# A change to a kernel

A Trainium2 kernel in Tile for eight cores. Each change is traced through the code before it is run; then its result is given, and at the end why.

## The reference

~~~python
import numpy as np
import jax
import jax.numpy as jnp
def _softmax(x, axis=-1):
    return jax.nn.softmax(x, axis=axis)
def _gelu(x):
    return jax.nn.gelu(x, approximate=True)
def _silu(x):
    return jax.nn.silu(x)
def _sigmoid(x):
    return jax.nn.sigmoid(x)
def _layernorm(x, axis=-1, eps=1e-05):
    m = jnp.mean(x, axis=axis, keepdims=True)
    v = jnp.var(x, axis=axis, keepdims=True)
    return (x - m) / jnp.sqrt(v + eps)
def _scatter_add(tgt, idx, src, axis=0):
    return tgt.at[idx].add(src)
def _segment_sum(src, seg, n):
    return jax.ops.segment_sum(src, seg, n)
kernel_name = 'mk_adj_preln_d2_adj_r2_cf1188'
def setup_float32(seed: int=0):
    np.random.seed(seed)
    _w = jnp.asarray
    def _rec_inputs():
        import jax
        import jax.numpy as jnp
        _gk = jax.random.key(0)
        x = 7.22e-05 + 1 * jax.random.normal(jax.random.fold_in(_gk, 1), (2048, 512), jnp.float32)
        _w = (1.0 + jnp.arange(2048, dtype=jnp.float32)) ** (-0.5)
        _w = _w / _w.mean()
        _pij = jnp.clip(0.00195312 * _w[:, None] * _w[None, :], 0.0, 1.0)
        _a = jax.random.uniform(jax.random.fold_in(_gk, 2), (2048, 2048)) < _pij
        _a = jnp.logical_or(_a, jnp.swapaxes(_a, -1, -2))
        _a = jnp.logical_or(_a, jnp.eye(2048, dtype=bool))
        _af = _a.astype(jnp.float32)
        _d = jnp.maximum(_af.sum(-1), 1.0) ** (-0.5)
        _af = _af * _d[..., :, None] * _d[..., None, :]
        adj = _af
        return (x, adj)
    x, adj = _rec_inputs()
    def _L0_gnn_setup():
        import jax, jax.numpy as jnp
        import numpy as np
        N = 4096
        D = 512
        def adjacent_mat(adj):
            adj = adj + jnp.eye(adj.shape[0], dtype=adj.dtype)
            deg = jnp.sum(adj, axis=1)
            dinv = jnp.where(deg > 0, deg ** (-0.5), 0.0).astype(adj.dtype)
            return dinv[:, None] * adj * dinv[None, :]
        key = jax.random.key(0)
        k1, k2 = jax.random.split(key)
        x = jax.random.normal(k1, (N, D), dtype=jnp.float32)
        Coefficient2 = 1e-08 * jnp.ones((N, N), dtype=jnp.float32)
        A = jax.random.uniform(k2, (N, N), dtype=jnp.float32)
        return {'x': x, 'Coefficient2': Coefficient2, 'A': A}
    _L0_gnn_all = _L0_gnn_setup()
    _L0_gnn_in = {k: v for k, v in _L0_gnn_all.items() if k in ()}
    del _L0_gnn_all
    def _L1_gnn_setup():
        import jax, jax.numpy as jnp
        import numpy as np
        ALPHA = 0.2
        NEG = -9000000000000000.0
        N, NFEAT, NHID, NHEADS = (2048, 512, 64, 8)
        EMB = NHID * NHEADS
        key = jax.random.key(0)
        ks = jax.random.split(key, 16)
        x = jax.random.normal(ks[0], (N, NFEAT), dtype=jnp.float32)
        adj = (jax.random.uniform(ks[1], (N, N)) < 0.01).astype(jnp.float32)
        adj = jnp.maximum(adj, jnp.eye(N, dtype=jnp.float32))
        s = 0.05
        W = jax.random.normal(ks[2], (NHEADS, NFEAT, NHID), dtype=jnp.float32) * s
        a1 = jax.random.normal(ks[3], (NHEADS, NHID), dtype=jnp.float32) * s
        a2 = jax.random.normal(ks[4], (NHEADS, NHID), dtype=jnp.float32) * s
        W1 = jax.random.normal(ks[5], (EMB // 2, EMB), dtype=jnp.float32) * s
        b1 = jnp.zeros((EMB // 2,), dtype=jnp.float32)
        W2 = jax.random.normal(ks[6], (NFEAT // 4, EMB // 2), dtype=jnp.float32) * s
        b2 = jnp.zeros((NFEAT // 4,), dtype=jnp.float32)
        W3 = jax.random.normal(ks[7], (NFEAT // 2, NFEAT // 4), dtype=jnp.float32) * s
        b3 = jnp.zeros((NFEAT // 2,), dtype=jnp.float32)
        W4 = jax.random.normal(ks[8], (NFEAT, NFEAT // 2), dtype=jnp.float32) * s
        b4 = jnp.zeros((NFEAT,), dtype=jnp.float32)
        return {'x': x, 'adj': adj, 'W': W, 'a1': a1, 'a2': a2, 'W1': W1, 'b1': b1, 'W2': W2, 'b2': b2, 'W3': W3, 'b3': b3, 'W4': W4, 'b4': b4}
    _L1_gnn_all = _L1_gnn_setup()
    _L1_gnn_in = {k: v for k, v in _L1_gnn_all.items() if k in ('W', 'a1', 'a2', 'W1', 'b1', 'W2', 'b2', 'W3', 'b3', 'W4', 'b4')}
    del _L1_gnn_all
    return {'x': x, 'adj': adj, 'L1_gnn_W': _L1_gnn_in['W'], 'L1_gnn_a1': _L1_gnn_in['a1'], 'L1_gnn_a2': _L1_gnn_in['a2'], 'L1_gnn_W1': _L1_gnn_in['W1'], 'L1_gnn_b1': _L1_gnn_in['b1'], 'L1_gnn_W2': _L1_gnn_in['W2'], 'L1_gnn_b2': _L1_gnn_in['b2'], 'L1_gnn_W3': _L1_gnn_in['W3'], 'L1_gnn_b3': _L1_gnn_in['b3'], 'L1_gnn_W4': _L1_gnn_in['W4'], 'L1_gnn_b4': _L1_gnn_in['b4']}
def reference_float32(x, adj, L1_gnn_W, L1_gnn_a1, L1_gnn_a2, L1_gnn_W1, L1_gnn_b1, L1_gnn_W2, L1_gnn_b2, L1_gnn_W3, L1_gnn_b3, L1_gnn_W4, L1_gnn_b4):
    import jax
    import jax.numpy as jnp
    def _L0_gnn_ref(x, Coefficient2, A):
        import jax, jax.numpy as jnp
        import numpy as np
        N = 4096
        D = 512
        def adjacent_mat(adj):
            adj = adj + jnp.eye(adj.shape[0], dtype=adj.dtype)
            deg = jnp.sum(adj, axis=1)
            dinv = jnp.where(deg > 0, deg ** (-0.5), 0.0).astype(adj.dtype)
            return dinv[:, None] * adj * dinv[None, :]
        A_c = jax.lax.stop_gradient(A)
        adj = adjacent_mat((A_c + A_c.T) * 0.5)
        y = Coefficient2 @ adj
        y = y @ x
        return y
    def _L1_gnn_ref(x, adj, W, a1, a2, W1, b1, W2, b2, W3, b3, W4, b4):
        import jax, jax.numpy as jnp
        import numpy as np
        ALPHA = 0.2
        NEG = -9000000000000000.0
        N, NFEAT, NHID, NHEADS = (2048, 512, 64, 8)
        EMB = NHID * NHEADS
        Wh = jnp.einsum('nf,hfd->hnd', x, W)
        e_src = jnp.einsum('hnd,hd->hn', Wh, a1)
        e_dst = jnp.einsum('hnd,hd->hn', Wh, a2)
        e = jax.nn.leaky_relu(e_src[:, :, None] + e_dst[:, None, :], ALPHA)
        e = jnp.where(adj[None] > 0, e, NEG)
        att = jax.nn.softmax(e, axis=-1)
        h = jnp.einsum('hnm,hmd->hnd', att, Wh)
        h = jax.nn.elu(h)
        enc = jnp.transpose(h, (1, 0, 2)).reshape(x.shape[0], -1)
        out = jax.nn.relu(enc @ W1.T + b1)
        out = jax.nn.relu(out @ W2.T + b2)
        out = jax.nn.relu(out @ W3.T + b3)
        out = out @ W4.T + b4
        return out
    h = jnp.maximum(_layernorm(x, axis=-1), 0.0)
    x = x + _L0_gnn_ref(h, adj, adj)
    h = jnp.maximum(_layernorm(x, axis=-1), 0.0)
    x = x + _L1_gnn_ref(h, adj, L1_gnn_W, L1_gnn_a1, L1_gnn_a2, L1_gnn_W1, L1_gnn_b1, L1_gnn_W2, L1_gnn_b2, L1_gnn_W3, L1_gnn_b3, L1_gnn_W4, L1_gnn_b4)
    return x
_drawn_inputs = setup_float32
def setup_float32(seed=0):
    import zlib
    import numpy as np
    out = dict(_drawn_inputs(seed))
    spreads = {'L1_gnn_b1': (0.0, 0.73),
     'L1_gnn_b2': (0.0, 0.377),
     'L1_gnn_b3': (0.0, 0.1),
     'L1_gnn_b4': (0.0, 0.1)}
    factors = {'L1_gnn_a1': 8.0, 'L1_gnn_a2': 8.0}
    for name, (base, spread) in spreads.items():
        noise = np.random.default_rng([zlib.crc32(name.encode()), seed]).standard_normal(out[name].shape)
        drawn = base * np.exp(spread * noise) if base else spread * noise
        out[name] = jnp.asarray(drawn.astype(out[name].dtype))
    for name, factor in factors.items():
        out[name] = (out[name] * factor).astype(out[name].dtype)
    return out
def setup_inputs():
    return {k: jnp.asarray(v).astype(jnp.bfloat16) for k, v in setup_float32(0).items()}
def reference(**inputs):
    out = reference_float32(**{k: v.astype(jnp.float32) for k, v in inputs.items()})
    return jax.tree.map(lambda v: v.astype(jnp.bfloat16), out)
~~~

## The kernel

This version passes the check below.

~~~python
import contextlib
from concourse.libnrt import PhysicalAddress, get_dma_mask_from_physical, logical_to_physical_core_id
from concourse import mybir
import concourse.bass as bass
BF = mybir.dt.bfloat16
F32 = mybir.dt.float32
ALU = mybir.AluOpType
AF = mybir.ActivationFunctionType
AX = mybir.AxisListType
GROUPS = [list(range(8))]
SPLIT = [(9, 12, 7)] * 3 + [(8, 12, 6), (8, 12, 5), (8, 12, 5)] + [(9, 12, 6)] * 2
KA, KB, KC = 8, 13, 12
I32 = mybir.dt.int32
BIG = 1e30
LIMIT = 60.0
NWARM = 11
def input_shard_spec():
    return {}
def kernel(tc, ins, outs):
    nc = tc.nc
    V, A, P, T = nc.vector, nc.scalar, nc.gpsimd, nc.tensor
    x, adj = ins["x"], ins["adj"]
    out = outs[0]
    A.preload_act_table_set("natural_log_exp_and_others")
    def gather(dst, src, i):
        inc = cc.remote_dma_broadcast_einops(dst, src, remote_sem=cc.sems[i], repeat="R p f -> S p R f")
        cc.wait_inc(cc.sems[i], inc, acquire=[dst])
    with contextlib.ExitStack() as es:
        sb = es.enter_context(tc.sbuf_pool(name="sb", bufs=1))
        pt = es.enter_context(tc.psum_pool(name="pt", bufs=2))
        pm = es.enter_context(tc.psum_pool(name="pm", bufs=3))
        pa = es.enter_context(tc.psum_pool(name="pa", bufs=3))
        ident = sb.tile([128, 128], BF, name="ident")
        onesf = sb.tile([128, 128], BF, name="onesf")
        P.memset(onesf[:], 1.0)
        P.affine_select(ident[:], onesf[:], pattern=[[-1, 128]], compare_op=ALU.is_equal, fill=0.0,
                        base=0, channel_multiplier=1)
        stat = sb.tile([128, 8, 4], F32, name="stat")
        zf0 = sb.tile([128, 4096], BF, name="zf0")
        zf1 = sb.tile([128, 4096], BF, name="zf1")
        zf1c = [zf1[:, c * 2048:(c + 1) * 2048].rearrange("p (r f) -> p r f", r=8) for c in range(2)]
        zf0c = [zf0[:, c * 2048:(c + 1) * 2048].rearrange("p (r f) -> p r f", r=8) for c in range(2)]
        dall = sb.tile([128, 8, 16], F32, name="dall")
        wst = [sb.tile([128, 8, 3, 2, 66], BF, name=f"wst{j}") for j in range(4)]
        cl = sb.tile([128, 8, 128], BF, name="cl")
        P.memset(cl[:], 0.0)
        P.memset(cl[0:16], 1.0)
        fin = [zf0[:].rearrange("p (r f) -> p r f", r=8), zf1[:].rearrange("p (r f) -> p r f", r=8)]
        cc = es.enter_context(tc.collective(replica_groups=GROUPS, sems=13,
                                            shared_outs=[stat[:], zf0[:], zf1[:], dall[:], cl[:], *(w[:] for w in wst)]))
        ET = mybir.EngineType
        es.enter_context(tc.manual_schedule(engines={ET.PE, ET.Activation, ET.DVE, ET.Pool}))
        zeros = sb.tile([128, 512], BF, name="zeros")
        V.memset(zeros[:], 0.0)
        brow = sb.tile([128, 2, 2, 128], BF, name="brow")
        P.memset(brow[:], 0.0)
        epst = sb.tile([128, 1], F32, name="epst")
        V.memset(epst[:], 1e-5)
        rr = sb.tile([128, 8, 256], BF, name="rr")
        V.memset(rr[:], 0.0)
        V.tensor_scalar(rr[0:8], ident[0:8, 0:8].unsqueeze(2).to_broadcast([8, 8, 256]), -1.0, None, op0=ALU.mult)
        sel = sb.tile([16, 8], BF, name="sel")
        P.tensor_tensor(sel[:], ident[0:16, 8:16], ident[0:16, 0:8], op=ALU.subtract)
        rsel = sb.tile([128, 4, 128], BF, name="rsel")
        P.memset(rsel[:], 0.0)
        P.tensor_copy(rsel[0:16], ident[0:16, 8:12].unsqueeze(2).to_broadcast([16, 4, 128]))
        r16 = sb.tile([128, 256], BF, name="r16")
        P.memset(r16[:], 0.0)
        sgn = sb.tile([16, 2], F32, name="sgn")
        P.memset(sgn[:, 0:1], -0.8)
        P.memset(sgn[0:8, 0:1], 0.0)
        identf = sb.tile([128, 128], F32, name="identf")
        P.tensor_copy(identf[:], ident[:])
        rd_ = nc.dram_tensor("rd_", (4, 256), BF)
        l0_cm = tc.sbuf_pool(name="l0", bufs=1)
        l0 = l0_cm.__enter__()
        row0 = nc.sync.partition_id() * 256
        arow = l0.tile([128, 2, 2048], BF, name="arow")
        acol = l0.tile([128, 16, 256], BF, name="acol")
        xo = sb.tile([128, 2, 512], BF, name="xo")
        xf = l0.tile([128, 16, 512], BF, name="xf")
        nc.sync.dma_start(out=xo[:], in_=x[bass.ds(row0, 256), :].rearrange("(t p) f -> p t f", p=128))
        for q in range(4):
            nc.sync.dma_start(out=arow[:, :, q * 512:(q + 1) * 512],
                              in_=adj[bass.ds(row0, 256), q * 512:(q + 1) * 512].rearrange("(t p) m -> p t m", p=128))
        for q in range(4):
            nc.sync.dma_start(out=acol[:, q * 4:(q + 1) * 4, :],
                              in_=adj[q * 512:(q + 1) * 512, bass.ds(row0, 256)].rearrange("(k p) n -> p k n", p=128))
        def load_x(lo, hi):
            nc.sync.dma_start(out=xf[:, lo:hi, :], in_=x[lo * 128:hi * 128, :].rearrange("(k p) f -> p k f", p=128))
        load_x(0, 4)
        load_x(4, 7)
        heat = pa.tile([128, 512], F32, name="heat", tag="acc")
        def warm(n):
            for _ in range(n):
                T.matmul(heat[:], lhsT=zeros[:, 0:128], rhs=zeros[:], start=True, stop=True, skip_group_check=True)
        warm(8)
        st = sb.tile([128, 2, 6], F32, name="st")
        mv = sb.tile([128, 2, 2], F32, name="mv")
        for t in range(2):
            V.bn_stats(st[:, t, :], xo[:, t, :])
            V.bn_aggr(mv[:, t, :], st[:, t, :])
        vare = sb.tile([128, 2], F32, name="vare")
        nmean = sb.tile([128, 2], F32, name="nmean")
        V.tensor_scalar(vare[:], mv[:, :, 1], 1e-5, None, op0=ALU.add)
        sqv = sb.tile([128, 2], F32, name="sqv")
        V.tensor_scalar(nmean[:], mv[:, :, 0], -1.0, None, op0=ALU.mult)
        rsum = sb.tile([128, 2, 5], F32, name="rsum")
        V.memset(rsum[:, :, 4:5], 1.0)
        junk = l0.tile([128, 2, 512], BF, name="junk")
        at = sb.tile([128, 16, 256], BF, name="at")
        sp = l0.tile([128, 16, 256], BF, name="sp")
        rs = sb.tile([128, 2], F32, name="rs")
        tps = []
        degp = pm.tile([128, 2], F32, name="degp", tag="mm")
        T.matmul(degp[:], lhsT=zeros[:, 0:128], rhs=zeros[:, 0:2], start=True, stop=False, skip_group_check=True)
        def sum_cols(q):
            for k in range(q * 4, q * 4 + 4):
                for t in range(2):
                    T.matmul(degp[:, t:t + 1], lhsT=acol[:, k, t * 128:(t + 1) * 128], rhs=onesf[:, 0:1], start=False,
                             stop=k == 15, skip_group_check=True)
        def sum_rows(q):
            A.activation(junk[:, 0, :], arow[:, 0, q * 512:(q + 1) * 512], AF.Copy, scale=0.5, accum_out=rsum[:, 0, q:q + 1])
            V.tensor_scalar(junk[:, 1, :], arow[:, 1, q * 512:(q + 1) * 512], 0.5, 0.0, op0=ALU.mult, op1=ALU.add,
                            accum_out=rsum[:, 1, q:q + 1])
        def turn(q):
            tps.append(pt.tile([128, 4, 256], BF, name="tp", tag="tp"))
            for kk in range(4):
                for t in range(2):
                    k = q * 4 + kk
                    T.transpose(tps[q][:, kk, t * 128:(t + 1) * 128], arow[:, t, k * 128:(k + 1) * 128], ident[:])
        def keep(eng, q):
            (eng.copy if eng is A else eng.tensor_copy)(at[:, q * 4:(q + 1) * 4, :], tps[q][:])
        def add_s(q):
            V.tensor_tensor(sp[:, q * 4:(q + 1) * 4, :], at[:, q * 4:(q + 1) * 4, :], acol[:, q * 4:(q + 1) * 4, :], op=ALU.add)
        sum_rows(0)
        turn(0)
        keep(A, 0)
        sum_rows(1)
        turn(1)
        keep(V, 1)
        sum_rows(2)
        sum_rows(3)
        turn(2)
        turn(3)
        for q in range(4):
            sum_cols(q)
        keep(A, 2)
        keep(V, 3)
        V.tensor_reduce(rs[:], rsum[:], axis=AX.X, op=ALU.add)
        A.activation(sqv[:], vare[:], AF.Ln)
        A.activation(sqv[:], sqv[:], AF.Exp, scale=0.5)
        add_s(0)
        add_s(1)
        warm(NWARM)
        deg = sb.tile([128, 2], F32, name="deg")
        qq_ = sb.tile([128, 2], F32, name="qq_")
        pay = sb.tile([128, 2, 2], F32, name="pay")
        dinv = sb.tile([128, 2], F32, name="dinv")
        dhal = sb.tile([128, 2], F32, name="dhal")
        V.scalar_tensor_tensor(deg[:], degp[:], 0.5, rs[:], op0=ALU.mult, op1=ALU.add)
        V.scalar_tensor_tensor(qq_[:], deg[:], 1e-30, vare[:], op0=ALU.max, op1=ALU.mult)
        add_s(2)
        A.activation(qq_[:], qq_[:], AF.Ln)
        A.activation(qq_[:], qq_[:], AF.Exp, scale=-0.5)
        V.scalar_tensor_tensor(pay[:, :, 0], deg[:], 0.0, qq_[:], op0=ALU.is_gt, op1=ALU.mult)
        V.tensor_mul(pay[:, :, 1], nmean[:], pay[:, :, 0])
        gather(stat[:], pay[:].rearrange("p t c -> p (t c)"), 0)
        for k in (7, 10, 13):
            V.tensor_copy(xf[:, k, 0:1], pay[:, 0, 0:1])
        add_s(3)
        load_x(7, 10)
        load_x(10, 13)
        load_x(13, 16)
        wsb = sb.tile([128, 4, 8, 64], BF, name="wsb")
        ab = sb.tile([128, 2, 512], BF, name="ab")
        w1 = sb.tile([128, 2, 512], BF, name="w1")
        w2 = sb.tile([128, 256], BF, name="w2")
        w3 = sb.tile([128, 2, 128], BF, name="w3")
        w4 = sb.tile([128, 4, 256], BF, name="w4")
        bb = sb.tile([128, 1], BF, name="bb")
        b4 = sb.tile([128, 512], BF, name="b4")
        for tl in (wsb[:, 0, 0, 0:1], wsb[:, 1, 0, 0:1], wsb[:, 2, 0, 0:1], wsb[:, 3, 0, 0:1], ab[:, 0, 0:1], ab[:, 1, 0:1],
                   w2[:, 0:1], w3[:, 0, 0:1]):
            P.tensor_copy(tl, pay[:, 0, 0:1])
        for i in range(2):
            nc.sync.dma_start(out=ab[:, i, :], in_=ins[f"L1_gnn_a{i + 1}"][:, :].flatten().partition_broadcast(128))
        for kt in range(4):
            nc.sync.dma_start(out=wsb[:, kt], in_=ins["L1_gnn_W"][:, kt * 128:(kt + 1) * 128, :].rearrange("h p d -> p h d"))
        nc.sync.dma_start(out=w2[:], in_=ins["L1_gnn_W2"][:, :])
        nc.sync.dma_start(out=w3[:], in_=ins["L1_gnn_W3"][:, :].rearrange("(t p) f -> p t f", p=128))
        go = l0.tile([128, 2, 512], BF, name="go")
        V.tensor_mul(dinv[:], sqv[:], pay[:, :, 0])
        V.tensor_scalar(dhal[:], dinv[:], 0.5, None, op0=ALU.mult)
        for t in range(2):
            P.tensor_scalar(go[:, t, :], xo[:, t, :], pay[:, t, 0:1], pay[:, t, 1:2], op0=ALU.mult, op1=ALU.add)
            P.tensor_scalar(go[:, t, :], go[:, t, :], 0.0, dinv[:, t:t + 1], op0=ALU.max, op1=ALU.mult)
        g = l0.tile([128, 16, 512], BF, name="g")
        for k in range(16):
            sc, bi = stat[:, k // 2, (k % 2) * 2:(k % 2) * 2 + 1], stat[:, k // 2, (k % 2) * 2 + 1:(k % 2) * 2 + 2]
            if k in (1, 3, 6, 8, 10, 12, 14):
                A.activation(g[:, k, :], xf[:, k, :], AF.Relu, bias=bi, scale=sc)
                continue
            eng = V
            eng.tensor_scalar(g[:, k, :], xf[:, k, :], sc, bi, op0=ALU.mult, op1=ALU.add)
            if k in (0, 2, 15):
                eng.tensor_scalar(g[:, k, :], g[:, k, :], 0.0, None, op0=ALU.max)
            elif k in (5, 9, 13):
                two = g[:, 4:6, :] if k == 5 else g[:, k - 2:k + 1:2, :]
                V.tensor_scalar(two, two, 0.0, None, op0=ALU.max)
        wa = sb.tile([128, 4, 2, 8], BF, name="wa")
        wt = l0.tile([128, 4, 2, 8, 64], BF, name="wt")
        waf = sb.tile([128, 4, 2, 8], F32, name="waf")
        def mul_wa(eng, i, c):
            eng.tensor_tensor(wt[:, c, i], wsb[:, c], ab[:, i, :].rearrange("p (h d) -> p h d", h=8), op=ALU.mult)
        def sum_wa(i, c):
            V.tensor_reduce(waf[:, c, i, :], wt[:, c, i], axis=AX.X, op=ALU.add)
        mask = sb.tile([128, 16, 256], BF, name="mask")
        mbias = sb.tile([128, 16 - KC, 256], BF, name="mbias")
        flip = sb.tile([128, KB - KA, 256], mybir.dt.uint16, name="flip")
        atg = at[:].rearrange("p (r t) n -> p t r n", t=2)
        zo = [l0.tile([128, 512], BF, name=f"zo{t}") for t in range(2)]
        zps = [pm.tile([128, 512], F32, name="zp", tag="mm") for t in range(2)]
        for t, k in [(t, k) for k in range(7) for t in range(2)] + [(t, k) for t in range(2) for k in range(7, 16)]:
            T.matmul(zps[t][:], lhsT=sp[:, k, t * 128:(t + 1) * 128], rhs=g[:, k, :], start=k == 0, stop=k == 15)
        mul_wa(P, 0, 0)
        for t in range(2):
            for c in range(2):
                cs = slice(c * 256, c * 256 + 256)
                V.scalar_tensor_tensor(zo[t][:, cs], zps[t][:, cs], dhal[:, t:t + 1], go[:, t, cs], op0=ALU.mult, op1=ALU.add)
                gather((zf1c if t else zf0c)[c], zo[t][:, cs], ((1, 10), (2, 12))[t][c])
            if t == 0:
                for c in range(1, 3):
                    mul_wa(P, 0, c)
                sum_wa(0, 0)
                V.tensor_scalar(flip[:], atg[:, 1, KA - 8:KB - 8], 0.0, 32768.0, op0=ALU.is_le, op1=ALU.mult)
            else:
                for tl in (w1[:, 0, 0:1], w4[:, 0, 0:1], bb[:], brow[0:1, 0, 0, 0:1], brow[0:1, 1, 0, 0:1], b4[:, 0:1]):
                    P.tensor_copy(tl, zo[1][0:tl.shape[0], 0:1])
                mul_wa(P, 0, 3)
                for c in range(4):
                    mul_wa(P, 1, c)
                nc.sync.dma_start(out=w1[:], in_=ins["L1_gnn_W1"][:, :].rearrange("(t p) f -> p t f", p=128))
                nc.sync.dma_start(out=b4[:], in_=ins["L1_gnn_b4"][:].partition_broadcast(128))
                nc.sync.dma_start(out=w4[:], in_=ins["L1_gnn_W4"][:, :].rearrange("(t p) f -> p t f", p=128))
                nc.sync.dma_start(out=bb[:], in_=ins["L1_gnn_b2"][:].rearrange("(t p) -> p t", p=128))
                nc.sync.dma_start(out=brow[0:1, 0], in_=ins["L1_gnn_b1"][:].rearrange("(x t p) -> x t p", x=1, p=128))
                nc.sync.dma_start(out=brow[0:1, 1], in_=ins["L1_gnn_b3"][:].rearrange("(x t p) -> x t p", x=1, p=128))
                sum_wa(0, 1)
                sum_wa(0, 2)
                V.tensor_scalar(mask[:].rearrange("p (t r) n -> p t r n", t=2), atg, 0.0, None, op0=ALU.is_gt)
                sum_wa(0, 3)
        V.tensor_copy(wa[:, :, 1], waf[:, :, 0])
        V.tensor_scalar(mbias[:], atg[:, 1, KC - 8:8], 0.0, -BIG, op0=ALU.is_le, op1=ALU.mult)
        for c in range(4):
            sum_wa(1, c)
        V.tensor_copy(wa[:, :, 0], waf[:, :, 1])
        bf32 = sb.tile([128, 1], F32, name="bf32")
        w1t = sb.tile([128, 4, 256], BF, name="w1t")
        w2t = sb.tile([128, 2, 128], BF, name="w2t")
        w3t = sb.tile([128, 256], BF, name="w3t")
        w4t = sb.tile([128, 2, 512], BF, name="w4t")
        tp = pt.tile([128, 4, 128], BF, name="tp2", tag="tp")
        for c in range(2):
            T.transpose(tp[:, c, :], w2[:, c * 128:(c + 1) * 128], ident[:])
            T.transpose(tp[:, 2 + c, :], w3[:, c, :], ident[:])
        A.copy(w2t[:], tp[:, 0:2, :])
        A.copy(w3t[:], tp[:, 2:4, :].rearrange("p a b -> p (a b)"))
        st2 = sb.tile([128, 2, 6], F32, name="st2")
        mv2 = sb.tile([128, 2, 2], F32, name="mv2")
        rs2 = sb.tile([128, 2], F32, name="rs2")
        nb2 = sb.tile([128, 2], F32, name="nb2")
        h2 = sb.tile([128, 2, 512], BF, name="h2")
        h2t = sb.tile([128, 4, 256], BF, name="h2t")
        yps = [pm.tile([128, 512], F32, name="yp", tag="mm") for t in range(2)]
        for t in range(2):
            T.matmul(yps[t][:], lhsT=ident[:], rhs=xo[:, t, :], start=True, stop=False, skip_group_check=True)
        for c in range(2):
            for t in range(2):
                for r in range(8):
                    T.matmul(yps[t][:, c * 256:c * 256 + 256], lhsT=at[:, r * 2, t * 128:(t + 1) * 128], rhs=zf0c[c][:, r, :],
                             start=False, stop=False, skip_group_check=True)
        for c in range(2):
            for t in range(2):
                for r in range(8):
                    T.matmul(yps[t][:, c * 256:c * 256 + 256], lhsT=at[:, r * 2 + 1, t * 128:(t + 1) * 128], rhs=zf1c[c][:, r, :],
                             start=False, stop=c == 1 and r == 7, skip_group_check=True)
        l0_cm.__exit__(None, None, None)
        at_cm = tc.sbuf_pool(name="att", bufs=1)
        ap_ = at_cm.__enter__()
        wk_cm = tc.sbuf_pool(name="wk", bufs=2)
        wk = wk_cm.__enter__()
        dpt = pm.tile([128, 288], F32, name="dp", tag="mm")
        dp = dpt[:, 0:32].rearrange("p (t h) -> p t h", t=2)
        dst = dpt[0:16, 32:288]
        wps = {}
        def make_d(t):
            for c in range(4):
                T.matmul(dp[:, t, :], lhsT=h2t[:, c, t * 128:(t + 1) * 128], rhs=wa[:, c].rearrange("p a h -> p (a h)"), start=c == 0, stop=c == 3)
        def make_w(g, t):
            if t == 0:
                wps[g] = (pm if g else pa).tile([128, 2, 2, 2, 64], F32, name="wp", tag="mm" if g else "acc")
            for j in range(2):
                for c in range(4):
                    T.matmul(wps[g][:, j, t].rearrange("p a d -> p (a d)"), lhsT=h2t[:, c, t * 128:(t + 1) * 128],
                             rhs=wsb[:, c, g * 4 + j * 2:g * 4 + j * 2 + 2].rearrange("p h d -> p (h d)"), start=c == 0, stop=c == 3)
        def ln_stats(t):
            V.bn_stats(st2[:, t, :], yps[t][:])
            V.bn_aggr(mv2[:, t, :], st2[:, t, :])
        def ln_scale(t):
            A.activation(rs2[:, t:t + 1], mv2[:, t, 1:2], AF.Ln, bias=epst[:, 0:1])
            A.activation(rs2[:, t:t + 1], rs2[:, t:t + 1], AF.Exp, scale=-0.5)
        def ln_turn(t, lo, hi, copy):
            hp = pt.tile([128, hi - lo, 128], BF, name=f"tph{hi - lo}", tag="tp")
            for c in range(lo, hi):
                T.transpose(hp[:, c - lo, :], h2[:, t, c * 128:(c + 1) * 128], ident[:])
            copy(h2t[:, lo:hi, t * 128:(t + 1) * 128], hp[:])
        w1p = pa.tile([128, 4, 256], BF, name="w1p", tag="acc")
        w4p = pa.tile([128, 2, 512], BF, name="w4p", tag="acc")
        for c in range(4):
            for t in range(2):
                T.transpose(w1p[:, c, t * 128:(t + 1) * 128], w1[:, t, c * 128:(c + 1) * 128], ident[:])
        ln_stats(0)
        V.tensor_scalar(nb2[:, 0:1], mv2[:, 0, 0:1], -1.0, None, op0=ALU.mult)
        A.activation(h2[:, 0, :], yps[0][:], AF.Relu, bias=nb2[:, 0:1])
        ln_stats(1)
        for c in range(2):
            V.tensor_scalar(h2[:, 1, c * 256:c * 256 + 256], yps[1][:, c * 256:c * 256 + 256], mv2[:, 1, 0:1], 0.0, op0=ALU.subtract, op1=ALU.max)
        ln_scale(0)
        for c in range(2):
            for t in range(4):
                T.transpose(w4p[:, c, t * 128:(t + 1) * 128], w4[:, t, c * 128:(c + 1) * 128], ident[:])
        ln_turn(0, 0, 4, A.copy)
        ln_scale(1)
        ln_turn(1, 0, 2, V.tensor_copy)
        ln_turn(1, 2, 4, V.tensor_copy)
        A.copy(w1t[:], w1p[:])
        make_d(0)
        make_d(1)
        flat = "p c n -> p (c n)"
        V.tensor_copy(w4t[:].rearrange(flat)[:, 0:256], w4p[:].rearrange(flat)[:, 0:256])
        make_w(0, 0)
        dso = sb.tile([128, 16, 2], F32, name="dso")
        vo = sb.tile([128, 2, 8], F32, name="vo")
        vr = sb.tile([128, 2, 8], F32, name="vr")
        co = sb.tile([128, 8], F32, name="co")
        clo = sb.tile([8, 128], BF, name="clo")
        rb = ap_.tile([128, 8, 256], BF, name="rb")
        c2 = ap_.tile([128, 16, 8, 2], BF, name="c2")
        negc = ap_.tile([128, 16, 8], F32, name="negc")
        who = ap_.tile([128, 4, 3, 2, 66], BF, name="who")
        def send_w(j):
            vj = vr[:, :, j * 2:j * 2 + 2].unsqueeze(3)
            V.tensor_tensor(who[:, j, 0:2, :, 0:64], wps[j // 2][:, j % 2], vj.to_broadcast([128, 2, 2, 64]), op=ALU.mult)
            (P if j else V).tensor_tensor(who[:, j, 2], who[:, j, 1], co[:, j * 2:j * 2 + 2].unsqueeze(2).to_broadcast([128, 2, 66]), op=ALU.mult)
            gather(wst[j][:].rearrange("p r t h d -> p r (t h d)"), who[:, j].rearrange("p t h d -> p (t h d)"), 4 + j)
        def make_rr(j):
            P.tensor_tensor(rr[0:16, 2 * j:2 * j + 2, :], r16[0:16].unsqueeze(1).to_broadcast([16, 2, 256]),
                            sel[:, 2 * j:2 * j + 2].unsqueeze(2).to_broadcast([16, 2, 256]), op=ALU.mult)
        V.tensor_tensor(dso[:].rearrange("p h t -> p t h"), dp, rs2[:].unsqueeze(2).to_broadcast([128, 2, 16]), op=ALU.mult)
        gather(dall[:], dso[:, 0:8].rearrange("p h t -> p (h t)"), 3)
        V.tensor_scalar(vo[:].rearrange("p t h -> p h t"), dso[:, 0:8], 60.0, -60.0, op0=ALU.min, op1=ALU.max)
        V.tensor_copy(w4t[:].rearrange(flat)[:, 256:1024], w4p[:].rearrange(flat)[:, 256:1024])
        for t in range(2):
            T.transpose(dst[:, t * 128:(t + 1) * 128], dso[:, :, t], identf[:])
        A.activation(vo[:], vo[:], AF.Exp, scale=0.2)
        A.activation(r16[0:16, :], dst, AF.Exp, scale=sgn[:, 0:1])
        A.activation(clo[:], dst[0:8, 128:256], AF.Exp, scale=0.8)
        gather(cl[0:8], clo[:], 11)
        make_rr(0)
        for h in range(2, 8):
            nc.sync.dma_start(out=rr[8 + h:9 + h, h, :], in_=r16[8 + h:9 + h, :])
        nc.sync.dma_start(out=rd_[:, :], in_=r16[12:16, :])
        nc.sync.dma_start(out=rb[:, 4:8, :].rearrange("p h n -> p (h n)"), in_=rd_[:, :].flatten().partition_broadcast(128))
        A.activation(co[:], dso[:, 0:8, 1], AF.Exp, scale=0.8)
        make_w(0, 1)
        rps = [pa.tile([128, 2, 256], F32, name="rp", tag="acc") for j in range(2)]
        for h in range(4):
            T.matmul(rps[h // 2][:, h % 2, :], lhsT=rsel[:, h, :], rhs=r16[:], start=True, stop=True, skip_group_check=True)
        V.tensor_tensor(vr[:], vo[:], rs2[:].unsqueeze(2).to_broadcast([128, 2, 8]), op=ALU.mult)
        for j in range(4):
            V.tensor_copy(who[:, j, 0:2, :, 64:66], vo[:, :, j * 2:j * 2 + 2].unsqueeze(3).to_broadcast([128, 2, 2, 2]))
        send_w(0)
        def make_c2(t, lo, hi):
            A.activation(c2[:, t * 8 + lo:t * 8 + hi], dall[:, lo:hi].rearrange("p r (h t) -> p r h t", t=2)[:, :, :, t].unsqueeze(3).to_broadcast([128, hi - lo, 8, 2]), AF.Exp, scale=0.8)
        make_c2(0, 0, 8)
        make_c2(1, 0, 1)
        A.copy(rb[:, 0, :], rps[0][:, 0, :])
        make_c2(1, 1, 8)
        A.activation(negc[:, KA:KB], c2[:, KA:KB, :, 0], AF.Copy, scale=-1.0)
        A.copy(rb[:, 1, :], rps[0][:, 1, :])
        enct = ap_.tile([128, 4, 256], BF, name="enct")
        accs, ens = {}, {}
        xms = {}
        def flip_r(h):
            lo, hi = SPLIT[h][:2]
            xms[h] = wk.tile([128, 4, 256], BF, name="xm")
            P.tensor_tensor(xms[h][:, 0:hi - lo].rearrange("p k n -> p (k n)").bitcast(I32).rearrange("p (k n) -> p k n", n=128),
                            rb[:, h, :].bitcast(I32).unsqueeze(1).to_broadcast([128, hi - lo, 128]),
                            flip[:, lo - KA:hi - KA].rearrange("p k n -> p (k n)").bitcast(I32).rearrange("p (k n) -> p k n", n=128), op=ALU.add)
        flip_r(0)
        qs = {}
        def head(h, ts=(0, 1), mid=None, late=None):
            j, b = h // 2, h % 2
            K1, K2, P1 = SPLIT[h]
            four = "p k (n two) -> p k n two"
            n = slice(ts[0] * 128, ts[-1] * 128 + 128)
            w = 128 * len(ts)
            sfx = "" if len(ts) == 2 else "h"
            xd = wk.tile([128, 9, 256], BF, name="xd")
            if ts[0] == 0:
                qs[h] = [wk.tile([128, m, 256], BF, name=f"q{i}", bufs=4) for i, m in enumerate((7, 3, 4, 4))]
            qd, qp, qc, qa = qs[h]
            V.tensor_tensor(xd[:, 0:K1, n].rearrange(four, two=2),
                            rb[:, h, n].unsqueeze(1).to_broadcast([128, K1, w]).rearrange(four, two=2),
                            c2[:, 0:K1, h, :].unsqueeze(2).to_broadcast([128, K1, w // 2, 2]), op=ALU.max)
            if mid:
                mid()
            V.tensor_tensor(qd[:, 0:P1, n], xd[:, 0:P1, n], mask[:, 0:P1, n], op=ALU.mult)
            def relus():
                for k in range(K1, K2):
                    A.activation(qc[:, k - K1, n], xms[h][:, k - K1, n], AF.Relu, bias=negc[:, k, h:h + 1])
            def ranks():
                for k in range(K2, 16, 512 // w):
                    g = min(512 // w, 16 - k)
                    gp = pt.tile([128, g, w], F32, name=f"gp{g}", tag="tp")
                    T.matmul(gp[:], lhsT=ident[:], rhs=mbias[:, k - KC:k - KC + g, n], start=True, stop=False, skip_group_check=True)
                    for i in range(g):
                        T.matmul(gp[:, i, :], lhsT=cl[:, k + i - 8, :], rhs=rr[:, h, n], start=False, stop=True, skip_group_check=True)
                    if late:
                        late()
                    A.activation(qa[:, k - K2:k - K2 + g, n], gp[:], AF.Relu)
            if h:
                relus()
            if h < 7 and ts[0] == 0:
                flip_r(h + 1)
            P.tensor_tensor(qp[:, 0:K1 - P1, n], xd[:, P1:K1, n], mask[:, P1:K1, n], op=ALU.mult)
            if h < 3:
                send_w(h + 1)
            ranks()
            if not h:
                relus()
            def mm(part):
                if b == 0 and part == 0:
                    accs[j, ts] = pa.tile([128, len(ts), 2, 65], F32, name="acc" + sfx, tag="acc")
                    T.matmul(accs[j, ts][:].rearrange("p t a d -> p (t a d)"), lhsT=zeros[:, 0:128], rhs=zeros[:, 0:130 * len(ts)],
                             start=True, stop=False, skip_group_check=True)
                acc = accs[j, ts]
                for t in ts if part == 0 else ():
                    for k in range(K1, 16):
                        T.matmul(acc[:, t - ts[0], b, :], lhsT=mask[:, k, t * 128:(t + 1) * 128], rhs=wst[j][:, k % 8, 2, b, 0:65],
                                 start=False, stop=False, skip_group_check=True)
                for t in ts:
                    for k in [*range(P1), *range(K1, 16)] if part == 0 else range(P1, K1):
                        q, i = (qd, k) if k < P1 else (qp, k - P1) if k < K1 else (qc, k - K1) if k < K2 else (qa, k - K2)
                        T.matmul(acc[:, t - ts[0], b, :], lhsT=q[:, i, t * 128:(t + 1) * 128], rhs=wst[j][:, k % 8, k // 8, b, 0:65],
                                 start=False, stop=k == K1 - 1, skip_group_check=True)
            return mm
        zzs, ees, zps_, ens, tps = {}, {}, {}, {}, {}
        far = sb.tile([128, 4], F32, name="far")
        bad = sb.tile([128, 1], BF, name="bad")
        flag = sb.tile([1, 1], mybir.dt.int32, name="flag")
        def check_range():
            V.tensor_reduce(far[:, 0:1], dall[:].rearrange("p r c -> p (r c)"), axis=AX.X, op=ALU.max, apply_absolute_value=True)
            V.tensor_reduce(far[:, 3:4], dso[:, 8:16].rearrange("p h t -> p (h t)"), axis=AX.X, op=ALU.max, apply_absolute_value=True)
        def check_rows():
            V.tensor_reduce(far[:, 1:2], accs[0, (0, 1)][:, :, 0, 64], axis=AX.X, op=ALU.min)
            V.tensor_scalar(far[:, 2:3], far[:, 1:2], 0.0, None, op0=ALU.is_le)
            V.tensor_tensor(far[:, 0:1], far[:, 0:1], far[:, 3:4], op=ALU.max)
            V.scalar_tensor_tensor(bad[:], far[:, 0:1], LIMIT, far[:, 2:3], op0=ALU.is_gt, op1=ALU.add)
        def sum_bad():
            fp = pm.tile([1, 1], F32, name="fp", tag="mm")
            T.matmul(fp[:], lhsT=onesf[:, 0:1], rhs=bad[:], start=True, stop=True)
            return fp
        def slow_attention(sl):
            onesl = sl.tile([128, 128], F32, name="onesl")
            diag = sl.tile([128, 4, 128], F32, name="diag")
            yes = sl.tile([128, 2048], BF, name="yes")
            no = sl.tile([128, 2048], BF, name="no")
            e = sl.tile([128, 2048], F32, name="e")
            pr = sl.tile([128, 2048], BF, name="pr")
            prt = sl.tile([128, 4, 128], BF, name="prt")
            iv = sl.tile([128, 8, 2, 8], F32, name="iv")
            top = sl.tile([128, 4], F32, name="top")
            zs = sl.tile([128, 64], F32, name="zs")
            es_ = sl.tile([128, 64], F32, name="es_")
            ens_ = sl.tile([128, 2, 64], BF, name="ens_")
            V.memset(onesl[:], 1.0)
            dv = dall[:].rearrange("p r (c t) -> p r t c", t=2)
            V.tensor_scalar(iv[:], dv, 60.0, -60.0, op0=ALU.min, op1=ALU.max)
            A.activation(iv[:], iv[:], AF.Exp, scale=-0.2)
            for t in range(2):
                for q in range(4):
                    mp = pt.tile([128, 4, 128], BF, name="mkp", tag="tp")
                    for kk in range(4):
                        T.transpose(mp[:, kk], mask[:, q * 4 + kk, t * 128:t * 128 + 128], ident[:])
                    V.tensor_copy(yes[:, q * 512:q * 512 + 512], mp[:].rearrange("p a m -> p (a m)"))
                V.tensor_scalar(no[:], yes[:], 1.0, 9e15, op0=ALU.subtract, op1=ALU.mult)
                for h in range(8):
                    j, b = h // 2, h % 2
                    for q in range(4):
                        ep = pt.tile([128, 512], F32, name="ep", tag="tp")
                        for kk in range(4):
                            i = q * 4 + kk
                            V.tensor_scalar(diag[:, kk], identf[:], dv[:, i % 8, i // 8, h:h + 1], None, op0=ALU.mult)
                        T.matmul(ep[:], lhsT=onesl[:], rhs=diag[:].rearrange("p a m -> p (a m)"), start=True, stop=True)
                        V.tensor_scalar(e[:, q * 512:q * 512 + 512], ep[:], dso[:, 8 + h, t:t + 1], None, op0=ALU.add)
                    V.scalar_tensor_tensor(e[:], e[:], 0.2, e[:], op0=ALU.mult, op1=ALU.max)
                    V.tensor_tensor(e[:], e[:], yes[:], op=ALU.mult)
                    V.tensor_tensor(e[:], e[:], no[:], op=ALU.add)
                    V.tensor_reduce(top[:, 0:1], e[:], axis=AX.X, op=ALU.max)
                    V.tensor_scalar(e[:], e[:], top[:, 0:1], None, op0=ALU.subtract)
                    A.activation(pr[:], e[:], AF.Exp, accum_out=top[:, 1:2])
                    zp = pt.tile([128, 64], F32, name="zps", tag="tp")
                    for q in range(4):
                        pp = pt.tile([128, 4, 128], BF, name="pp", tag="tp")
                        for kk in range(4):
                            i = q * 4 + kk
                            T.transpose(pp[:, kk], pr[:, i * 128:i * 128 + 128], ident[:])
                            V.tensor_scalar(prt[:, kk], pp[:, kk], iv[:, i % 8, i // 8, h:h + 1], None, op0=ALU.mult)
                            T.matmul(zp[:], lhsT=prt[:, kk], rhs=wst[j][:, i % 8, i // 8, b, 0:64], start=i == 0, stop=i == 15)
                    V.reciprocal(top[:, 2:3], top[:, 1:2])
                    V.tensor_scalar(zs[:], zp[:], top[:, 2:3], None, op0=ALU.mult)
                    V.tensor_scalar(es_[:], zs[:], 0.0, None, op0=ALU.min)
                    A.activation(es_[:], es_[:], AF.Exp)
                    V.scalar_tensor_tensor(ens_[:, b], es_[:], -1.0, zs[:], op0=ALU.add, op1=ALU.max)
                    if b:
                        pe_ = pt.tile([128, 128], BF, name="pe_", tag="tp")
                        T.transpose(pe_[:], ens_[:].rearrange("p a d -> p (a d)"), ident[:])
                        A.copy(enct[:, j, t * 128:t * 128 + 128], pe_[:])
            for t in range(2):
                if t:
                    new_banks(t)
                for j in range(4):
                    add_w1(j, t)
        def norm_a(j):
            acc = accs[j, (0, 1)]
            rd = wk.tile([128, 2, 2], F32, name="rd")
            zz = zzs[j] = wk.tile([128, 2, 2, 64], F32, name="zz")
            ees[j] = wk.tile([128, 2, 2, 64], F32, name="ee")
            zps_[j] = wk.tile([128, 2, 2, 64], F32, name="zp2")
            V.reciprocal(rd[:], acc[:, :, :, 64])
            yield
            V.tensor_tensor(zz[:], acc[:, :, :, 0:64], rd[:].unsqueeze(3).to_broadcast([128, 2, 2, 64]), op=ALU.mult)
            yield
            V.tensor_scalar(zps_[j][:], zz[:], 0.0, -1.0, op0=ALU.max, op1=ALU.add)
        def norm_b(j):
            A.activation(ees[j][:], zzs[j][:], AF.Exp)
        def norm_c(j):
            en = ens[j, (0, 1)] = wk.tile([128, 2, 2, 64], BF, name="en2")
            V.scalar_tensor_tensor(en[:], ees[j][:], 1.0, zps_[j][:], op0=ALU.min, op1=ALU.add)
        def last_a(ts):
            acc = accs[3, ts]
            rd = wk.tile([128, 2], F32, name="rd1")
            zz = zzs[3, ts] = wk.tile([128, 2, 64], F32, name="zz1")
            zp = wk.tile([128, 2, 64], F32, name="zp1")
            ee = wk.tile([128, 2, 64], F32, name="ee1")
            en = ens[3, ts] = wk.tile([128, 1, 2, 64], BF, name="en1")
            V.reciprocal(rd[:], acc[:, 0, :, 64])
            V.tensor_tensor(zz[:], acc[:, 0, :, 0:64], rd[:].unsqueeze(2).to_broadcast([128, 2, 64]), op=ALU.mult)
            A.activation(ee[:], zz[:], AF.Exp)
            V.tensor_scalar(zp[:], zz[:], 0.0, -1.0, op0=ALU.max, op1=ALU.add)
            return lambda: V.scalar_tensor_tensor(en[:, 0], ee[:], 1.0, zp[:], op0=ALU.min, op1=ALU.add)
        def norm_d(j, ts=(0, 1)):
            tp = tps[j, ts] = (pm if len(ts) == 2 else pt).tile([128, 128 * len(ts)], BF, name=f"tpe{len(ts)}", tag="mm" if len(ts) == 2 else "tp")
            for i in range(len(ts)):
                T.transpose(tp[:, i * 128:(i + 1) * 128], ens[j, ts][:, i].rearrange("p a d -> p (a d)"), ident[:])
        def norm_e(j, ts=(0, 1), copy=A.copy):
            copy(enct[:, j, ts[0] * 128:ts[-1] * 128 + 128], tps[j, ts][:])
        def add_bias(ps, i):
            T.matmul(ps[:].rearrange("p a n -> p (a n)"), lhsT=zeros[:, 0:128], rhs=zeros[:, 0:256], start=True, stop=False, skip_group_check=True)
            for o in range(2):
                T.matmul(ps[:, o, :], lhsT=brow[:, i, o, :], rhs=onesf[:], start=False, stop=False, skip_group_check=True)
        o1p, o3p = {}, {}
        def new_banks(t):
            o1p[t] = pa.tile([128, 2, 128], F32, name=f"o1p{t}", tag="acc")
            add_bias(o1p[t], 0)
        def new_bank3(t):
            o3p[t] = (pa if t else pm).tile([128, 2, 128], F32, name=f"o3p{t}", tag="acc" if t else "mm")
            add_bias(o3p[t], 1)
        def add_w1(j, t):
            for o in range(2):
                T.matmul(o1p[t][:, o, :], lhsT=w1t[:, j, o * 128:(o + 1) * 128], rhs=enct[:, j, t * 128:(t + 1) * 128],
                         start=False, stop=j == 3, skip_group_check=True)
        ta, tb = (0,), (1,)
        o1 = ap_.tile([128, 2, 2, 128], BF, name="o1")
        o2 = ap_.tile([128, 2, 128], BF, name="o2")
        o3 = ap_.tile([128, 2, 2, 128], BF, name="o3")
        mms, nrm = {}, {}
        def step(j):
            if j not in nrm:
                nrm[j] = norm_a(j)
            next(nrm[j], None)
        for h in range(6):
            if h == 5:
                norm_b(0)
            mms[h] = head(h, mid={4: lambda: step(0), 5: lambda: norm_c(0)}.get(h))
            if h == 0:
                make_w(1, 0)
                make_w(1, 1)
                A.copy(rb[:, 2:4, :], rps[1][:])
                V.tensor_copy(bf32[:], bb[:])
            elif h == 1:
                for t in range(2):
                    T.matmul(yps[t][:], lhsT=ident[:], rhs=b4[:], start=False, stop=True, skip_group_check=True)
            elif h == 2:
                check_range()
            if h >= 2:
                mms[h - 2](1)
            if h == 3:
                step(0)
            elif h == 4:
                step(0)
                check_rows()
            elif h == 5:
                fp = sum_bad()
                V.tensor_copy(flag[:], fp[:])
                step(1)
            if h >= 1:
                mms[h - 1](0)
        norm_d(0)
        mms[6, 0] = head(6, ta, mid=lambda: step(1), late=lambda: norm_b(1))
        norm_e(0)
        step(1)
        mms[4](1)
        mms[5](0)
        mms[7, 0] = head(7, ta, mid=lambda: norm_c(1))
        unsafe = nc.values_load(flag[:], engines=[ET.PE, ET.Activation, ET.DVE], min_val=0, max_val=256)
        mms[5](1)
        step(2)
        mms[6, 0](0)
        norm_d(1)
        norm_e(1)
        mms[6, 1] = head(6, tb, mid=lambda: step(2), late=lambda: norm_b(2))
        step(2)
        mms[6, 0](1)
        mms[7, 0](0)
        mms[7, 0](1)
        def last_ta():
            last_c = last_a(ta)
            norm_c(2)
            last_c()
        def turn_ta():
            mms[6, 1](0)
            new_banks(0)
            norm_d(2)
            mms[6, 1](1)
            norm_d(3, ta)
            norm_e(3, ta, V.tensor_copy)
            norm_e(2, copy=V.tensor_copy)
        mms[7, 1] = head(7, tb, mid=last_ta, late=turn_ta)
        def relu(dst, src, bias=None):
            A.activation(dst, src, AF.Relu, **({} if bias is None else {"bias": bias}))
        def keep_warm(n):
            for _ in range(n):
                T.matmul(heat2[0][:], lhsT=zeros[:, 0:128], rhs=zeros[:], start=True, stop=True, skip_group_check=True)
        heat2 = []
        def mlp(t, n=0):
            if t:
                relu(o1[:, t], o1p[t][:])
            else:
                V.tensor_scalar(o1[:, t], o1p[t][:], 0.0, None, op0=ALU.max)
            keep_warm(n)
            yield
            o2p = pt.tile([128, 128], F32, name="o2p", tag="tp")
            for c in range(2):
                T.matmul(o2p[:], lhsT=w2t[:, c, :], rhs=o1[:, t, c, :], start=c == 0, stop=c == 1)
            relu(o2[:, t], o2p[:], bf32[:, 0:1])
            new_bank3(t)
            keep_warm(n)
            yield
            for o in range(2):
                T.matmul(o3p[t][:, o, :], lhsT=w3t[:, o * 128:(o + 1) * 128], rhs=o2[:, t, :], start=False, stop=True, skip_group_check=True)
            relu(o3[:, t], o3p[t][:])
            keep_warm(n)
            yield
            for c in range(2):
                T.matmul(yps[t][:], lhsT=o3[:, t, c, :], rhs=w4t[:, c, :], start=False, stop=c == 1, skip_group_check=True)
            if t:
                A.copy(fin[t][:, 0, :], yps[t][:])
            else:
                V.tensor_copy(fin[t][:, 0, :], yps[t][:])
        def usual_end():
            for j in (0, 1, 3, 2):
                add_w1(j, 0)
            m0 = mlp(0)
            next(m0)
            mms[7, 1](0)
            mms[7, 1](1)
            next(m0)
            last_c = last_a(tb)
            next(m0)
            last_c()
            new_banks(1)
            for j in range(3):
                add_w1(j, 1)
            norm_d(3, tb)
            norm_e(3, tb)
            for _ in m0:
                pass
            add_w1(3, 1)
            heat2.append(pt.tile([128, 512], F32, name="heat2", tag="tp"))
            for _ in mlp(1, 1):
                pass
        with tc.If(unsafe == 0, preferred_fallthrough_block=True) as usual:
            usual_end()
        with usual.Else():
            with tc.sbuf_pool(name="sl", bufs=1) as sl:
                slow_attention(sl)
            for t in range(2):
                for _ in mlp(t):
                    pass
        wk_cm.__exit__(None, None, None)
        orow = out[:, :].rearrange("(r t p) f -> p r t f", p=128, t=2)
        nc.sync.dma_start(out=orow[:, 0, 0, :], in_=fin[0][:, 0, :])
        for arm in tc.SwitchCoreId([ET.Pool], n=128):
            node, here, rank = arm.node_id_4, int(arm) % 128, arm.logical % 8
            def physical(r):
                return logical_to_physical_core_id(arm.logical - rank + r, node, trn_type="TRN2")
            root = PhysicalAddress.from_phys(physical(0), node_id=node)
            for t in range(2):
                if rank:
                    cc.remote_dma(fin[t][:, rank, :], fin[t][:, 0, :], remote_sem=cc.sems[8 + t], pid=root.pnc, routing_id=root.rid,
                                  dma_engine_mask=get_dma_mask_from_physical(here, physical(0)))
                else:
                    inc = sum(get_dma_mask_from_physical(physical(r), here).bit_count() for r in range(1, 8))
                    cc.wait_inc(cc.sems[8 + t], inc, acquire=[fin[t][:, 1:8, :]])
        nc.sync.dma_start(out=orow[:, 1:8, 0, :], in_=fin[0][:, 1:8, :])
        nc.sync.dma_start(out=orow[:, 0, 1, :], in_=fin[1][:, 0, :])
        nc.sync.dma_start(out=orow[:, 1:8, 1, :], in_=fin[1][:, 1:8, :])
        at_cm.__exit__(None, None, None)
~~~

## The check

Each version is built for the chip and then run in the instruction-level simulator with its race detector on. The run must end, and the outputs must be finite and agree with the reference within bounds. A version can fail by a data race, a semaphore race, a deadlock, NaN or inf, wrong values, a read of memory that it has not written, or a refusal by the build. The simulator fills memory that was never written with NaN and refuses most reads of bytes that still belong to an earlier tile. Tile gives a tile its slot at its first write; tiles of one tag take their slots in the order in which the code first writes them, while other ready work may be reordered; a deadlock over slots is found when the kernel is built.

## Change 1, to the kernel above

~~~diff
--- before.py
+++ after.py
@@ -568,9 +568,8 @@
         def norm_e(j, ts=(0, 1), copy=A.copy):
             copy(enct[:, j, ts[0] * 128:ts[-1] * 128 + 128], tps[j, ts][:])
         def add_bias(ps, i):
-            T.matmul(ps[:].rearrange("p a n -> p (a n)"), lhsT=zeros[:, 0:128], rhs=zeros[:, 0:256], start=True, stop=False, skip_group_check=True)
             for o in range(2):
-                T.matmul(ps[:, o, :], lhsT=brow[:, i, o, :], rhs=onesf[:], start=False, stop=False, skip_group_check=True)
+                T.matmul(ps[:, o, :], lhsT=brow[:, i, o, :], rhs=onesf[:], start=o == 0, stop=False, skip_group_check=True)
         o1p, o3p = {}, {}
         def new_banks(t):
             o1p[t] = pa.tile([128, 2, 128], F32, name=f"o1p{t}", tag="acc")
@@ -689,11 +688,12 @@
             mms[7, 1](1)
             next(m0)
             last_c = last_a(tb)
+            new_banks(1)
+            add_w1(0, 1)
             next(m0)
             last_c()
-            new_banks(1)
-            for j in range(3):
-                add_w1(j, 1)
+            add_w1(1, 1)
+            add_w1(2, 1)
             norm_d(3, tb)
             norm_e(3, tb)
             for _ in m0:
~~~

### Trace

1. The diff, hunk by hunk.
   - `add_bias`: the zeroing matmul over 256 columns is gone. The o=0 bias matmul now carries `start=True` and o=1 carries `start=False`. It touches the `o1p` tiles (`pa`, tag "acc") and the `o3p` tiles (tag "mm" for t=0, "acc" for t=1).
   - `usual_end`, added: `new_banks(1)` and `add_w1(0, 1)` now precede the third `next(m0)`.
   - `usual_end`, removed: the old `new_banks(1)` and the loop over j in 0..2. `add_w1(1, 1)` and `add_w1(2, 1)` follow `last_c()`.

2. Without the zeroing, does half 1 add onto an earlier tile's sums? The tile is [128, 2, 128] F32: 1024 bytes per partition, inside one 2 KiB bank. The o=0 matmul has K=128 and M=128, so it writes columns 0..127 on partitions 0..127. The Trainium skill's PSUM page says a first matmul clears the written-bits of the whole 2 KiB bank over every quadrant it writes; here that is all four. The o=1 matmul then finds columns 128..255 clear and overwrites them, setting their bits. TensorE matmuls complete in program order, so the o=0 clear cannot come after the o=1 write. Stale data is never added.

3. Are all 256 columns written before any later read? o=0 gives columns 0..127 and o=1 gives 128..255, each on 128 partitions. `add_w1` and the `w3t` matmuls use `start=False` on those columns, whose bits are now set, so they add to the bias. No later `start=True` falls in the same tile. The written-bit behaviour makes the first o=1 access an overwrite rather than an accumulation on old bytes.

4. Is the bias value unchanged? `lhsT=brow[:, i, o, :]` is [128, 128] with row 0 holding the bias and the rest zeroed by `P.memset(brow[:], 0.0)`. `rhs=onesf[:]` is all ones. Each output row m gets b[o*128+m]; for i=0 this is b1 and for i=1 it is b3. Zero plus the bias in F32 equals the bias, so the removed matmul contributed nothing numerically. Its slot-release wait passes to o=0, now the tile's first write.

5. Does the earlier `new_banks(1)` find an "acc" slot? `pa` has 3 slots. The late first writes run `accs[3, ta]`, `accs[3, tb]`, `o1p0`, `o1p1`, `o3p1`. When `o1p1` is written, `accs[2, (0, 1)]` has been read by `norm_a(2)`; `accs[3, ta]` has been read by `last_a(ta)` on DVE inside `head(7, tb)`, before the branch. A slot therefore frees through DVE work issued earlier, which needs no later PE instruction.

6. Could PE and DVE wait on each other at the new place? PE order is now `mms[7, 1](1)`, the `new_banks(1)` pair, `add_w1(0, 1)`, then the `w3t` matmuls. The readers of `accs[3, tb]` are the reciprocal and multiply of `last_a(tb)`; they need only `mms[7, 1]`, already ahead on PE. `o3p1` comes later, in `mlp(1, 1)`, when `o1p1` has been read. No cycle forms, and the order of "acc" first writes is as before.

7. Who writes what `add_w1(0, 1)` reads? `enct[:, 0, 128:256]` comes from `norm_e(0)`, which copies both halves before the branch. `add_w1(1, 1)` reads what `norm_e(1)` wrote. `add_w1(2, 1)` reads what `norm_e(2, copy=V.tensor_copy)` wrote inside `turn_ta`. `w1t` was copied from `w1p` long before. `add_w1(3, 1)` still follows `norm_e(3, tb)`, and j runs 0, 1, 2, 3 with `stop` only on the last.

8. Does the move make a bank collision? Two live tiles hold separate banks. PE on `o1p1` overlaps DVE on `accs[3, tb]` or ACT on `o3p0`, all in other banks; reuse of a slot waits for its readers.

9. Does the Else arm still work? `slow_attention` calls `new_banks(1)` at t=1 and then `add_w1(j, 1)` for four j. `o1p0`, opened in `turn_ta` by the new `add_bias`, serves either arm. Its halves stay initialised as in step 2.

10. Forecast: no fault is established. The riskiest new access is the o=1 bias matmul without `start`; it closes on the o=0 `start=o == 0` matmul, which clears the whole bank first. The forecast is a pass.

Verdict before the run: it passes the check (chance of passing: 88 in 100).

### Result

The version passed the check.

## Why change 1 passed

A near version gave wrong values:

~~~text
AssertionError: relative error 6.482137e-02 > 2e-2
assert 0.06482136923798343 < 0.02
~~~

From that version to this one:

~~~diff
--- before.py
+++ after.py
@@ -570,5 +570,5 @@
         def add_bias(ps, i):
             for o in range(2):
-                T.matmul(ps[:, o, :], lhsT=brow[:, i, o, :], rhs=onesf[:], start=True, stop=False, skip_group_check=True)
+                T.matmul(ps[:, o, :], lhsT=brow[:, i, o, :], rhs=onesf[:], start=o == 0, stop=False, skip_group_check=True)
         o1p, o3p = {}, {}
         def new_banks(t):
~~~

The change could most easily have broken in `add_bias`, which without the zeroing matmul must open a whole bank with two matmuls. The rule, from the Trainium skill's PSUM page: a first matmul clears the written-bits, not the data, of the whole 2 KiB bank in each quadrant it writes, and a matmul without that flag overwrites where the bit is clear and adds where it is set.

Each half of the tile is 128 F32 columns, 512 bytes, so both halves share one bank. With `start=o == 0`, the o=0 matmul clears the bank and writes columns 0..127. The o=1 matmul then finds its own bits clear, overwrites, and leaves half 0's bits set. The later `start=False` matmuls of `add_w1` and `w3t` therefore add to both bias halves.

The near version had `start=True` on both. Its o=1 matmul cleared half 0's bits, so the first `start=False` matmul on half 0 overwrote the bias there. The first 128 entries of `L1_gnn_b1` and of `L1_gnn_b3` were lost, for both values of t. That gives finite, wrong values, as in "relative error 6.482137e-02 > 2e-2"; the flag is the only line that differs.

The moved `new_banks(1)` likely takes the slot of `accs[3, ta]`, which `last_a(ta)` reads before the branch.

On a chip. No chip run of this version is shown, and a pass in the simulator leaves that open.

The trace in hindsight. Steps 2 and 3 decided it: o=0 clears the bank, o=1 overwrites clear columns, and no later `start=True` falls in the tile.

Step 6 is false in "PE order is now `mms[7, 1](1)`, the `new_banks(1)` pair". The second `next(m0)` lies between them and issues two `w2t` matmuls into `o2p` and, through `new_bank3(0)`, two bias matmuls into `o3p0`. The conclusion that no cycle forms survives, since those four do not need `o1p1`.

The pass settles the doubts over a deadlock and over order in the arm that was taken. Which arm was taken is not printed; it is likely `usual_end`. Step 9's claim about the other arm is then not run and rests on the code.

To carry over. When a zeroing matmul is dropped from a PSUM tile whose parts share one bank and the same quadrants, and an earlier part is still added onto after a later one is opened, check that only the first matmul issued there carries `start=True` and that every part is written before it is accumulated on.
